# A change to a kernel

A Trainium2 kernel in raw Bass. Each change is traced through the code before it is run; then its result is given, and at the end why.

## The inputs

From the reference program:

~~~python
kernel_name = 'mk_seq_preln_d2_jaxref_r8_9b7748'
~~~

The reference program's inputs, by name, type and shape:

~~~text
L0_attn_x: float32 [1, 1024, 256]
L0_attn_Wq: float32 [256, 2048]
L0_attn_Wk: float32 [256, 2048]
L0_attn_Wv: float32 [256, 2048]
L0_attn_Wo: float32 [2048, 256]
L0_attn_betas: float32 [1, 16, 1, 128]
L0_ffn_gate_w: float32 [16, 256]
L0_ffn_w_gate_up: float32 [16, 256, 352]
L0_ffn_w_down: float32 [16, 176, 256]
L0_ffn_shared_gate_up: float32 [256, 704]
L0_ffn_shared_down: float32 [352, 256]
L1_attn_W_Q: float32 [256, 256]
L1_attn_W_K: float32 [256, 256]
L1_attn_W_V: float32 [256, 256]
L1_ffn_router_w: float32 [8, 256]
L1_ffn_gate_w: float32 [8, 176, 256]
L1_ffn_up_w: float32 [8, 176, 256]
L1_ffn_down_w: float32 [8, 256, 176]
~~~

## The kernel

This version passes the check below. Parts that the changes do not touch are left out, as marked.

~~~python
from contextlib import ExitStack
import concourse.bass as bass
from concourse import mybir
F32 = mybir.dt.float32
F32R = mybir.dt.float32r
BF16 = mybir.dt.bfloat16
I32 = mybir.dt.int32
ALU = mybir.AluOpType
ACT = mybir.ActivationFunctionType
AX = mybir.AxisListType
P = 128
T = 1024
D = 256
NT = T // P
KD = D // P
HALF = T // 2
TPH = NT // 2
EPS = 1e-5
H, DK, SEG = 16, 128, 64
NSEG = T // SEG
HQ = 4
NQ = H // HQ
GROUP = 2
MC = DK + 1
SCORE_SCALE = float(1.0 / DK ** 0.5)
GAMMA, SCALE_BASE = 0.96875, 64
# ... lines 27 to 34 left out
def table_columns(experts, picks):
    at, begin = {}, 0
    for name, n in (("upper", P), ("lane", P), ("full", NT), ("earlier", experts * experts),
                    ("block", blocks_of(experts, picks)), ("row", 1), ("tile", picks * NT),
                    ("spare", blocks_of(experts, picks)), ("rank", experts), ("one", 1), ("first", 1)):
        at[name] = begin, begin + n
        begin += n
    return at
def fr(ap):
    return ap.bitcast(F32)
class Norm:
# ... lines 46 to 63 left out
    def invert(self, pool, n, half):
        tiles = slice(half * TPH, (half + 1) * TPH)
# ... lines 66 to 68 left out
    def statistics(self, dve, n, half, loaded=None):
# ... lines 70 to 78 left out
        at = slice(half * TPH, (half + 1) * TPH)
        dve.tensor_scalar(self.var_eps[:, at], self.mean_var[:, at, 1], EPS, None, ALU.add)\
# ... lines 81 to 94 left out
    def high(self, act, n, half, banks):
        for k in range(KD):
            b = KD * half + k
            act.wait_ge(self.xT_done, 4 * n + b + 1)
            act.activation(self.xh[:, k, half * HALF:(half + 1) * HALF], banks[b][:, :], ACT.Copy)\
# ... lines 100 to 122 left out
class SharedTiles:
    def __init__(self, weights):
        self.weights = weights
        self.rows = [min(P, SHARED - j * P) for j in range(-(-SHARED // P))]
    def load(self, sp, stage, j, loaded):
        w, rows = self.weights, self.rows[j]
        gate = w["shared_gate_up"][:, j * P:j * P + rows]
        up = w["shared_gate_up"][:, SHARED + j * P:SHARED + j * P + rows]
        down = w["shared_down"][j * P:j * P + rows, :]
        for i, src in ((0, gate), (1, up)):
            dst = stage[:, i, :].rearrange("p (k n) -> p k n", k=KD)[:, :, 0:rows]
            sp.dma_start(dst, src.rearrange("(k p) n -> p k n", p=P)).then_inc(loaded, 16)
        sp.dma_start(stage[0:rows, 2, :], down).then_inc(loaded, 16)
# ... lines 136 to 143 left out
def delta_attention(nc, outer, norm, carried, x, ident, ident_ready, scratch, x_in, Wq, Wk, Wv, Wo, betas, mask_in,
                    place_in, next_tiles, signals):
    with ExitStack() as ctx:
# ... lines 147 to 154 left out
        L = [bank(f"local{i}") for i in range(2)]
# ... lines 156 to 158 left out
        w_high = [sb(f"w_high{i}", [P, KD, HQ * DK], F32R) for i in range(2)]
        w_low = [sb(f"w_low{i}", [P, KD, HQ * DK], F32R) for i in range(2)]
# ... lines 161 to 164 left out
        mask = sb("mask", [P, SEG])
        beta_t, beta_e = sb("beta_t", [P, H]), sb("beta_e", [P, H])
        beta, one_less_beta = sb("beta", [P, H]), sb("one_less_beta", [P, H])
        beta_q, one_less_q = sb("beta_q", [P, HQ]), sb("one_less_q", [P, HQ])
        start = sb("memory_start", [P, GROUP * MC])
        qT, kT = carried.space, sb("kT", [P, HQ, T])
        sqk = sb("sigma", [P, HQ, NT, 4, SEG])
        sk = [sb(f"sigma_k{i}", [P, HALF]) for i in range(2)]
        skt = sb("sigma_k_tokens", [P, HQ, NT, DK])
        v = sb("v", [P, NT, HQ * DK])
        read = sb("memory_reading", [P, 2, HQ, TPH, DK])
        att = sb("attT", [P, 2, HQ, HALF])
        mz = [sb(f"memory_copy{g}", [P, GROUP, MC]) for g in range(2)]
        nr = [sb(f"denominators{g}", [P, GROUP]) for g in range(2)]
        dl = [[sb(f"minus_delta{g}{par}", [P, GROUP, MC]) for par in range(2)] for g in range(2)]
        sm = sb("scores", [P, NT, SEG])
# ... lines 181 to 186 left out
        pTs = [x_space[:, (2 + i) * HALF:(3 + i) * HALF] for i in range(2)]
# ... lines 188 to 206 left out
        pT_ready, pTs_ready, bt_ready, bt_copied = (
# ... lines 208 to 213 left out
        norm.xn[0] = att[:, 0, :, :].rearrange("p h t -> p (h t)").rearrange("p (t d) -> p t d", d=D)
        norm_banks = [*A, *L]
        STAGES, STEPS = 2 * NQ, NSEG // 2
        early = SEG - SEG // NQ
# ... lines 218 to 233 left out
        def w_cols(w, turn):
            return w[:, bass.ts(turn, HQ * DK)].rearrange("(k p) n -> p k n", p=P)
        with nc.Block() as block:
            @block.sync
            def _(sp):
                x_tiles = x_in.rearrange("a (t p) n -> p (a t) n", p=P)
                for t in range(0, NT, 2):
                    sp.dma_start(x[:, t:t + 2, :], x_tiles[:, t:t + 2, :]).then_inc(x_loaded[t // 2], 16)
                sp.dma_start(w_staged[:, :, :], w_cols(Wq, 0)).then_inc(w_loaded, 16)
                sp.dma_start(mask[:, :], mask_in).then_inc(mask_loaded, 16)
                sp.dma_start(beta_t[:, :], betas).then_inc(beta_loaded, 16)
                def load_weights(w, turn, splits):
                    sp.wait_ge(low_done, splits)
                    sp.dma_start(w_staged[:, :, :], w_cols(w, turn)).then_inc(w_loaded, 16)
                def store_out(it, half, n):
                    tokens = scratch.rearrange("(b s q h m) d -> b s q h m d", b=2, s=STEPS, h=HQ, m=4)
                    sp.wait_ge(y_copied, n + 1)
                    for h in range(HQ):
                        sp.dma_start(tokens[half, :, bass.ds(it, 1), h, :, :],
                                     y_out[32 * h:32 * h + 32, :]).then_inc(y_stored, 16)
                for i, w in enumerate((Wk, Wv)):
                    sp.dma_start(at_start[i][:, :, :], w_cols(w, 0)).then_inc(start_loaded[i], 16)
                sp.dma_start(wo[:, :, :], Wo.rearrange("(i p) n -> p i n", p=P)).then_inc(wo_loaded, 16)
                load_weights(Wq, 0, 1)
                load_weights(Wk, 0, 4)
                def turn(it, first, last):
                    load_weights(Wv, it, 6 * it + 5)
                    if not first:
                        store_out(it - 1, 0, 2 * it - 2)
                    if not last:
                        load_weights(Wq, it + 1, 6 * it + 6)
                        load_weights(Wk, it + 1, 6 * it + 7)
                        load_weights(Wv, it + 1, 6 * it + 8)
                    if not first:
                        store_out(it - 1, 1, 2 * it - 1)
                    if not last:
                        load_weights(Wq, it + 1, 6 * it + 9)
                        load_weights(Wk, it + 1, 6 * it + 10)
                all_turns(sp, turn)
                sp.wait_ge(sigma_ready, 8 * STAGES)
                sp.dma_start(x[:, 0:TPH, :], x_tiles[:, 0:TPH, :]).then_inc(x_reloaded[0], 16)
                sp.wait_ge(sc_ready, 2 * STAGES)
                sp.dma_start(place[:, :, :], place_in).then_inc(place_loaded, 16)
                sp.wait_ge(y_stored, 64 * (STAGES - 2))
                of_segment = scratch.rearrange("(b t par r) d -> b par r t d", b=2, t=TPH, par=2)
                for par in range(2):
# ... lines 280 to 286 stand in the diff
                sp.dma_start(y_in[0], scratch.rearrange("(t p) d -> p t d", p=P)[:, 0:TPH, :]).then_inc(y_loaded[0], 16)
            @block.gpsimd
            def _(pool):
                pool.memset(ones[:, :], 1.0).then_inc(consts_set, 1)
                pool.memset(start[:, :], 0.0).then_inc(consts_set, 1)
                pool.wait_ge(consts_set, 2)
                pool.memset(start[:, :].rearrange("p (g c) -> p g c", g=GROUP)[:, :, DK:MC], -1.0 / DK)\
                    .then_inc(consts_set, 1)
                norm.set_power(pool)
                for half in range(2):
                    norm.invert(pool, 0, half)
                one = ones[:, 0:1].unsqueeze(2).to_broadcast([P, KD, DK])
                heads = [slice(h * DK, (h + 1) * DK) for h in range(HQ)]
                def split(i, n, start=None):
                    if start is not None:
                        pool.wait_ge(start_loaded[start], 16)
                        w_stage = at_start[start]
                    else:
                        pool.wait_ge(w_loaded, 16 * n - 32)
                        w_stage = w_staged
                    for of in heads:
                        last = pool.tensor_tensor(w_high[i][:, :, of], w_stage[:, :, of], one, ALU.mult)
                    last.then_inc(high_done, 1)
                    pool.wait_ge(high_done, n)
                    for of in heads:
                        last = pool.tensor_tensor(w_low[i][:, :, of], w_stage[:, :, of], fr(w_high[i][:, :, of]),
                                                  ALU.subtract)
                    last.then_inc(low_done, 1)
                def set_constants():
                    for g in range(2):
                        for par in range(2):
                            rows = slice(par * SEG, (par + 1) * SEG)
                            pool.wait_ge(consts_set, 3 + 2 * (2 * g + par))
                            pool.memset(dl[g][par][:, :, :], 0.0).then_inc(consts_set, 1)
                            pool.wait_ge(consts_set, 4 + 2 * (2 * g + par))
                            pool.memset(dl[g][par][rows, :, DK:MC], -1.0).then_inc(consts_set, 1)
                    pool.wait_ge(consts_set, 11)
                    pool.memset(probs[:, :, :], 0.0).then_inc(consts_set, 1)
                def shift_scores(n):
                    pool.wait_ge(max_ready, n + 1)
                    pool.tensor_tensor(sm[:, :, :], sm[:, :, :], mx[:, :].unsqueeze(2).to_broadcast([P, NT, SEG]),
                                       ALU.subtract).then_inc(shifted, 1)
                def probabilities(n, before=True):
                    pool.wait_ge(inv_ready, n + 1)
                    if before:
                        pool.wait_ge(pT_ready, 2 * n)
                    for par in range(2):
                        rows = slice(par * SEG, (par + 1) * SEG)
                        pool.tensor_tensor(probs[rows, :, par * SEG:(par + 1) * SEG], sm[rows, :, :],
                                           rs[rows, :].unsqueeze(2).to_broadcast([SEG, NT, SEG]), ALU.mult)\
# ... lines 337 to 367 left out
                with pool.Fori(0, STAGES - 3) as i:
                    stage(i + 1)
                stage(STAGES - 2, False, True, False)
                stage(STAGES - 1, False, False, False)
                norm.invert(pool, 1, 0)
            @block.tensor
            def _(pe):
# ... lines 375 to 384 left out
                def project(n, half, u, free=None, at_start=None):
# ... lines 386 to 398 left out
                    for k in range(KD):
                        if u < 8:
                            i, h = u // 4, u % 4
                            cols = slice(half * HALF, (half + 1) * HALF)
                            last = split3(pe, b[:, :],
                                          (w_high[i][:, k, h * DK:(h + 1) * DK], w_low[i][:, k, h * DK:(h + 1) * DK]),
                                          (xh[:, k, cols], xl[:, k, cols]), k == 0, k == KD - 1)
                        else:
                            j = half * TPH + u - 8
                            last = split3(pe, b[:, :], (xh[:, k, j * P:(j + 1) * P], xl[:, k, j * P:(j + 1) * P]),
                                          (w_high[0][:, k, :], w_low[0][:, k, :]), k == 0, k == KD - 1)
                    last.then_inc(proj_ready, 1)
                def turn_sigma_k(n, half, h, at_start=None):
                    b = A[SIGMA_K_BANK[h]] if at_start is None else at_start
                    if at_start is not None:
                        pass
                    elif h < 2:
                        pe.wait_ge(qk_copied, 8 * n + h + 7)
                    else:
                        pe.wait_ge(skt_copied, 4 * n + h)
                    pe.wait_ge(sigma_ready, 8 * n + h + 5)
                    for t in range(TPH):
                        last = pe.transpose(b[:, t * P:(t + 1) * P], sk[h % 2][:, t * P:(t + 1) * P], ident[:, :])
                    last.then_inc(skt_ready, 1)
                def seed(g):
                    pe.matmul(MM[g][:, 0:GROUP * MC], ident[:, :], start[:, :], start=True, stop=True,
                              skip_group_check=True).then_inc(upd_ready[g], 1)
                def read_memory(it, g, s):
                    pair, par = s // 2, s % 2
                    pe.wait_ge(mem_copied[g], 16 * it + s + 1)
                    for hh in range(GROUP):
                        last = pe.matmul(KQ[g][:, hh * MC:(hh + 1) * MC],
                                         sqk[:, GROUP * g + hh, pair, 2 * par:2 * par + 2, :], mz[g][:, hh, :],
                                         start=True, stop=True)
                    last.then_inc(kq_ready[g], 1)
                def update_memory(it, g, s):
                    pair, par = s // 2, s % 2
                    pe.wait_ge(dl_ready[g], 15 * it + s + 1)
                    for hh in range(GROUP):
                        last = pe.matmul(MM[g][:, hh * MC:(hh + 1) * MC], skt[:, GROUP * g + hh, pair, :],
                                         dl[g][par][:, hh, :], start=False, stop=True, skip_group_check=True)
                    last.then_inc(upd_ready[g], 1)
                def scores(n, half, pp):
                    for s in range(STEPS):
                        for hh in range(GROUP):
                            h, pair, par = GROUP * pp + hh, s // 2, s % 2
                            seg = slice((half * STEPS + s) * SEG, (half * STEPS + s + 1) * SEG)
                            at = (hh * TPH + pair) * SEG
                            last = pe.matmul(L[0][par * SEG:(par + 1) * SEG, at:at + SEG], qT[:, h, seg], kT[:, h, seg],
                                             start=True, stop=True)
                    last.then_inc(sc_ready, 1)
                def turn_probs(n, pp, hh):
# ... lines 451 to 462 stand in the diff
                        last = pe.transpose(L[READINGS_BANK[h]][:, t * P:(t + 1) * P], read[:, half, h, t, :], ident[:, :])
                    last.then_inc(at_ready, 1)
                def project_out(half, part):
                    rows = att[:, half, :, :].rearrange("p h t -> p (h t)")
                    for i in part:
                        last = pe.matmul(A[1][:, 0:D], rows[:, i::H], wo[:, i, :], start=(i == 0), stop=(i == H - 1))
                        if i == H - 1:
                            last.then_inc(wo_ready, 1)
                def slot(it, half, m, first, last):
                    n = 2 * it + half
                    ahead, behind = not (last and half), not (first and not half)
                    if m == 0:
                        if behind:
                            pe.wait_ge(bt_copied, 4 * n - 1)
                        scores(n, half, 0)
                    if m == 6:
                        if behind:
                            pe.wait_ge(att_ready, 4 * n - 1)
                        pe.wait_ge(masked, 2 * n + 1)
                        scores(n, half, 1)
                    if behind and m in READINGS_AT:
                        h = READINGS_AT[m]
                        if h == 0:
                            pe.wait_ge(bt_copied, 4 * n)
                            for g in range(2):
                                pe.wait_ge(read_ready[g], STEPS * n)
                        elif h == 2:
                            pe.wait_ge(masked, 2 * n + 1)
                        else:
                            pe.wait_ge(att_ready, 4 * n - 4 + (h + 1) // 2)
                        turn_reading(1 - half, h)
                    if m == 8:
                        pe.wait_ge(p_ready, 4 * n + 2)
                        pe.wait_ge(masked, 2 * n + 2)
                        turn_probs(n, 0, 0)
                        if behind:
                            pe.wait_ge(att_ready, 4 * n)
                        turn_probs(n, 0, 1)
                    if m == 12:
                        pe.wait_ge(p_ready, 4 * n + 4)
                        for hh in range(2):
# ... lines 504 to 511 stand in the diff
                                turn_sigma_k(n + 1, 1 - half, u)
                                continue
                            free = None
                            if u == 0:
                                free = v_copied, 4 * n + 4
                            elif u == 1:
                                free = (skt_copied, 4 * n + 4) if first else (y_copied, n - 1)
                            project(n + 1, 1 - half, u, free)
                    out_at = OUT_AT if ahead else LAST_OUT_AT
                    if behind and m in out_at:
                        if m == min(out_at):
                            pe.wait_ge(att_ready, 4 * n)
                            if ahead:
                                pe.wait_ge(skt_copied, 4 * n + 8)
                            else:
                                pe.wait_ge(y_copied, n - 1)
                        project_out(1 - half, out_at[m])
                def turn(it, first, last):
                    for half in range(2):
                        n = 2 * it + half
                        pe.wait_ge(sigma_ready, 8 * n + 8)
                        pe.wait_ge(skt_copied, 4 * n + 4)
                        for at in range(STEPS):
                            s = half * STEPS + at
                            read_memory(it, 0, s)
                            if s:
                                update_memory(it, 1, s - 1)
                            else:
                                seed(1)
                            slot(it, half, 2 * at, first, last)
                            read_memory(it, 1, s)
                            if s < NSEG - 1:
                                update_memory(it, 0, s)
                            elif not last:
                                seed(0)
                            slot(it, half, 2 * at + 1, first, last)
                norm.wait_split(pe, 0, 0)
                for i, (what, u) in enumerate(AT_START):
                    if i == 2:
                        norm.wait_split(pe, 0, 1)
                    if i >= 4:
                        wait_copied(*AT_START[i - 4])
                    if what == "turn":
                        turn_sigma_k(0, 0, u, norm_banks[i % 4])
                    else:
# ... lines 557 to 562 left out
                n = STAGES
                for h in range(HQ):
                    if h == 0:
                        pe.wait_ge(bt_copied, 4 * n)
# ... lines 567 to 575 left out
                pe.wait_ge(y_copied, STAGES)
                for t in range(TPH):
                    last = pe.matmul(L[t // 2][:, t % 2 * D:(t % 2 + 1) * D], place[:, t, :], y_out[:, :],
                                     start=True, stop=True)
                    if t % 2:
                        last.then_inc(placed, 1)
            @block.scalar
            def _(act):
                act.wait_ge(w_loaded, 16)
                act.activation(w_high[0][:, :, :], w_staged[:, :, :], ACT.Copy).then_inc(high_done, 1)
                for half in range(2):
                    norm.high(act, 0, half, norm_banks)
                act.wait_ge(beta_loaded, 16)
                act.activation(beta_e[:, :], beta_t[:, :], ACT.Exp, scale=-1.0).then_inc(beta_exp, 1)
                def copy_projection(n, half, u, at_start=None):
                    bank = A[PROJECT_BANK[u]] if at_start is None else at_start
                    act.wait_ge(proj_ready, 12 * n + u + 1)
                    if u < 8:
                        if u >= 2:
                            act.wait_ge(sigma_ready, 8 * n + u - 1)
                        act.activation(e[u % 2][:, :], bank[:, :], ACT.Exp)
                        act.activation((qT, kT)[u // 4][:, u % 4, half * HALF:(half + 1) * HALF], bank[:, :],
                                       ACT.Copy).then_inc(qk_copied, 1)
                    else:
                        act.activation(v[:, half * TPH + u - 8, :], bank[:, :], ACT.Copy).then_inc(v_copied, 1)
                def copy_sigma_k(n, half, h, at_start=None):
                    bank = A[SIGMA_K_BANK[h]] if at_start is None else at_start
                    act.wait_ge(skt_ready, 4 * n + h + 1)
                    act.activation(skt[:, h, half * TPH:(half + 1) * TPH, :],
                                   bank[:, :].rearrange("p (t c) -> p t c", t=TPH), ACT.Copy)\
                       .then_inc(skt_copied, 1)
                def copy_memory(it, g, n):
                    act.wait_ge(upd_ready[g], 16 * it + n + 1)
                    act.activation(mz[g][:, :, :], MM[g][:, 0:GROUP * MC].rearrange("p (h c) -> p h c", h=GROUP),
                                   ACT.Copy).then_inc(mem_copied[g], 1)
                def scale_reading(it, g, s):
                    half, pair, par = s // STEPS, s % STEPS // 2, s % 2
                    rows = slice(SEG, P) if par == 0 else slice(0, SEG)
                    act.wait_ge(nr_ready[g], 16 * it + s + 1)
                    for hh in range(GROUP):
                        last = act.activation(read[rows, half, GROUP * g + hh, pair, :],
                                              KQ[g][rows, hh * MC:hh * MC + DK], ACT.Copy, scale=nr[g][rows, hh:hh + 1])
                    last.then_inc(read_ready[g], 1)
                def exp_scores(n, pp):
                    act.wait_ge(shifted, 2 * n + pp + 1)
                    act.activation(sm[:, :, :], sm[:, :, :], ACT.Exp).then_inc(exp_ready, 1)
                def copy_probs(n, pp):
                    for hh in range(2):
# ... lines 624 to 634 stand in the diff
                    act.wait_ge(wo_ready, n + 1)
                    act.activation(y_out[:, :], A[1][:, 0:D], ACT.Copy).then_inc(y_copied, 1)
                def copy_ahead(it, half, m, last):
                    n = 2 * it + half
                    if not (last and half):
                        for what, u in AHEAD_AT.get(m - 1, ()):
                            (copy_sigma_k if what == "turn" else copy_projection)(n + 1, 1 - half, u)
                def slot(it, half, m, first, last):
                    n = 2 * it + half
                    if m == 0 and not first:
                        copy_out(n - 2, None)
                    if m in (4, 9):
                        exp_scores(n, m // 8)
                    if m in (9, 13):
                        copy_probs(n, (m - 9) // 4)
                    if m in (11, 15):
                        if m == 11 and not half:
                            act.wait_ge(beta_q_set, it + 1)
                        scale_local(n, half, (m - 11) // 4)
                def turn(it, first, last):
                    for half in range(2):
                        for at in range(STEPS):
                            s = half * STEPS + at
                            copy_ahead(it, half, 2 * at, last)
                            copy_memory(it, 1, s)
                            scale_reading(it, 0, s)
                            slot(it, half, 2 * at, first, last)
                            copy_ahead(it, half, 2 * at + 1, last)
                            if s < NSEG - 1:
                                copy_memory(it, 0, s + 1)
                            elif not last:
                                copy_memory(it, 0, NSEG)
                            scale_reading(it, 1, s)
                            slot(it, half, 2 * at + 1, first, last)
                for i, (what, u) in enumerate(AT_START):
                    (copy_sigma_k if what == "turn" else copy_projection)(0, 0, u, norm_banks[i % 4])
                copy_memory(0, 0, 0)
                all_turns(act, turn)
                copy_out(STAGES - 2)
                copy_out(STAGES - 1)
            @block.vector
            def _(dve):
                for half in range(2):
                    norm.statistics(dve, 0, half, x_loaded)
                for half in range(2):
# ... lines 680 to 691 left out
                def by_segment(t, par):
                    return t.rearrange("p (a b c) -> p a b c", b=2, c=SEG)[:, :, par, :]
                def sigma(n, half, u):
# ... lines 695 to 705 left out
                    for par in range(2):
                        block_at = 1 + par if i == 0 else 3 * par
                        out = sqk[:, h, half * TPH:(half + 1) * TPH, block_at, :]
                        if i:
                            last = dve.tensor_copy(out, by_segment(sk[h % 2][:, :], par))
                        else:
                            last = dve.scalar_tensor_tensor(out=out, in0=by_segment(natural, par), scalar=0.0,
                                                            in1=by_segment(e[u % 2][:, :], par), op0=ALU.max, op1=ALU.add)
                    last.then_inc(sigma_ready, 1)
                def step(it, g, s):
                    pair, par = s // 2, s % 2
                    rows = slice(par * SEG, (par + 1) * SEG)
                    dve.wait_ge(kq_ready[g], 16 * it + s + 1)
                    both = KQ[g][:, 0:GROUP * MC].rearrange("p (h c) -> p h c", h=GROUP)
                    dve.reciprocal(nr[g][:, :], both[:, :, DK]).then_inc(nr_ready[g], 1)
# ... lines 721 to 723 left out
                    for hh in range(GROUP):
                        h = GROUP * g + hh
                        last = dve.scalar_tensor_tensor(
                            out=dl[g][par][rows, hh, 0:DK], in0=KQ[g][rows, hh * MC:hh * MC + DK],
                            scalar=nr[g][rows, hh:hh + 1], in1=v[rows, pair, h * DK:(h + 1) * DK],
                            op0=ALU.mult, op1=ALU.subtract)
                    last.then_inc(dl_ready[g], 1)
                def mask_scores(n, before):
# ... lines 732 to 734 left out
                    dve.scalar_tensor_tensor(
                        out=sm[:, :, :], in0=L[0][:, :].rearrange("p (a c) -> p a c", a=NT), scalar=SCORE_SCALE,
                        in1=mask[:, :].unsqueeze(1).to_broadcast([P, NT, SEG]), op0=ALU.mult, op1=ALU.add)\
# ... lines 738 to 745 left out
                def add_reading(n, half, h):
                    dve.wait_ge(at_ready, 4 * n + h + 1)
                    src = L[READINGS_BANK[h]][:, :].rearrange("p (a b c) -> p a b c", b=2, c=SEG)
                    dst = att[:, half, h, :].rearrange("p (a b c) -> p a b c", b=2, c=SEG)
                    for par in range(2):
                        last = dve.scalar_tensor_tensor(
                            out=dst[:, :, par, :], in0=src[:, :, 1 - par, :], scalar=beta_q[:, h:h + 1],
                            in1=dst[:, :, par, :], op0=ALU.mult, op1=ALU.add)
                    last.then_inc(att_ready, 1)
                def set_beta(it):
                    dve.tensor_scalar(beta_q[:, :], beta[:, bass.ts(it, HQ)], 1.0, None, ALU.mult)
                    dve.tensor_scalar(one_less_q[:, :], one_less_beta[:, bass.ts(it, HQ)], 1.0, None, ALU.mult)\
# ... lines 758 to 773 left out
                def turn(it, first, last):
                    for half in range(2):
                        dve.wait_ge(v_copied, 8 * it + 4 * half + 4)
                        for at in range(STEPS):
                            for g in range(2):
                                step(it, g, half * STEPS + at)
                                slot(it, half, 2 * at + g, first, last)
# ... lines 781 to 787 left out
                for h in range(HQ):
                    add_reading(STAGES - 1, 1, h)
# ... lines 790 to 796 left out
                for par in range(2):
                    rows = slice(par * SEG, par * SEG + early)
                    dve.tensor_tensor(x[rows, TPH:NT, :], x[rows, TPH:NT, :], y_in[1][rows, :, :], ALU.add)\
# ... lines 800 to 802 left out
                for b in range(2):
                    dve.wait_ge(placed, b + 1)
                    at = slice(TPH + 2 * b, TPH + 2 * b + 2)
                    dve.tensor_tensor(x[:, at, :], x[:, at, :], L[b][:, :].rearrange("p (t d) -> p t d", d=D), ALU.add)
def sparse_layer(nc, outer, norm, carried, x, ident, ident_ready, tag, experts, picks, w, tiles=None, next_w=None,
                 out=None, signals=()):
    with ExitStack() as ctx:
# ... lines 810 to 815 left out
        E, K, KT = experts, picks, picks * NT
        NB = blocks_of(E, K)
        shared = tiles is not None
        units = 2 * len(tiles.rows) if shared else 0
        N = 1 if shared else 3
        BEHIND = 4 if out is None else 0
        RING, ROW = (4, D) if out is None else (8, 2 * D)
# ... lines 823 to 826 left out
        SLOTS = slice(COUNTS + (NT + 1) * E, COUNTS + (NT + 1) * E + 2 * NB)
        xh, xl = norm.xh, norm.xl
        rows = nc.dram_tensor(f"rows_{tag}", (T, ROW), F32).ap()
# ... lines 830 to 835 left out
        at = table_columns(E, K)
        def const(name):
            lo, hi = at[name]
# ... lines 839 to 859 left out
        before, begin = sb("before", [P, E, E]), sb("begin", [P, E])
# ... lines 861 to 916 left out
        with nc.Block() as block:
            @block.sync
            def _(sp):
# ... lines 920 to 922 left out
                if out is not None:
                    for half in range(2):
                        sp.dma_start(rows[half * HALF:(half + 1) * HALF, D:2 * D].rearrange("(t p) d -> p t d", p=P),
# ... lines 926 to 945 left out
            def _(pool):
                if shared:
# ... lines 948 to 955 left out
                    last = tiles.rows[2]
# ... lines 957 to 985 left out
                def gather(b):
                    pool.indirect_dma_start(
                        out=xs[b % RING][:, :], out_offset=None, in_=rows[:, :],
# ... lines 989 to 1016 left out
            def _(pe):
                pe.wait_ge(ident_ready, 2)
                norm.turn(pe, N, 0, acc)
                def logits(half):
                    if half == 0:
                        pe.wait_ge(router_split if shared else router_loaded, 1 if shared else 16)
                    if shared:
                        norm.wait_split(pe, N, half)
                    else:
                        pe.wait_ge(turned_done, KD * half + KD)
                    for t in range(half * TPH, (half + 1) * TPH):
                        tok = slice(t * P, (t + 1) * P)
                        if shared:
                            to = R[:, 2 * t * E:2 * (t + 1) * E]
                        else:
                            to = R[:, t * E:(t + 1) * E]
                        for k in range(KD):
                            if shared:
                                pe.matmul(to, xh[:, k, tok], router_split3[:, k, :, :].rearrange("p a e -> p (a e)"),
                                          start=k == 0, stop=False, skip_group_check=True)
                                last = pe.matmul(to[:, 0:E], xl[:, k, tok], router_split3[:, k, 0, :],
                                                 start=False, stop=k == KD - 1, skip_group_check=True)
                            else:
                                last = pe.matmul(to, turned[:, k, tok], router[:, k, :], start=k == 0, stop=k == KD - 1)
                    last.then_inc(l_ready, 1)
                def project(n, i):
                    q, half = n // 2, n % 2
                    count, cols = tiles.rows[q], slice(half * HALF, (half + 1) * HALF)
# ... lines 1045 to 1050 left out
                    for k in range(KD):
                        of = slice(k * P, k * P + count)
# ... lines 1053 to 1058 left out
                def down(n):
                    q, half = n // 2, n % 2
                    count = tiles.rows[q]
                    pe.wait_ge(hl_done, n + 1)
                    d = (w_high[q][0:count, 2, :], w_low[q][0:count, 2, :])
                    for t in range(TPH):
                        tok = slice(t * P, (t + 1) * P)
# ... lines 1066 to 1103 left out
                        last = pe.transpose(XT[b % 2][:, k * P:(k + 1) * P], xs[b % RING][:, k * P:(k + 1) * P],
                                            ident[:, :])
                    last.then_inc(xt_ready, 1)
                def block_gate_up(b, first):
                    pe.wait_ge(xt_copied, b + 1)
                    if b >= 2:
                        pe.wait_ge(block_gated, b - 1)
                    for k in range(KD):
                        last = pe.matmul(GU[b % 2][:, 0:2 * INTER], xT[b % 2][:, k, :],
                                         flat[:, bass.ds(first + k * 2 * INTER, 2 * INTER)],
                                         start=k == 0, stop=k == KD - 1)
                    last.then_inc(gu_ready, 1)
                def turn_hidden(b):
                    pe.wait_ge(block_gated, b + 1)
                    if b >= 2:
                        pe.wait_ge(ht_copied, b - 1)
                    for k in range(KD):
                        last = pe.transpose(HT[b % 2][:, k * P:(k + 1) * P], h[b % 2][:, k * P:(k + 1) * P], ident[:, :])
                    last.then_inc(ht_ready, 1)
                def block_down(b, first):
                    pe.wait_ge(ht_copied, b + 1)
                    if b >= 2:
                        pe.wait_ge(y_copied, b - 1)
                    for k, count in enumerate((P, INTER - P)):
                        last = pe.matmul(Y[b % 2][:, 0:D], hT[b % 2][0:count, k, :],
                                         flat[0:count, bass.ds(first + 4 * INTER + k * D, D)],
                                         start=k == 0, stop=k == 1)
                    last.then_inc(y_ready, 1)
                if shared:
                    norm.wait_split(pe, N, 0)
                    project(0, 0)
                    norm.turn(pe, N, 1, acc)
                    project(0, 1)
                    logits(0)
                    logits(1)
                    gate_up(1)
                    down(0)
                    count_tokens()
                    gate_up(2)
                    down(1)
                    gate_up(3)
                    down(2)
                    gate_up(4)
                    number_slots()
                    down(3)
                    gate_up(5)
# ... lines 1150 to 1157 stand in the diff
                def find_weights(b):
                    return pe.value_load(weight_at[b:b + 1, 0:1], min_val=0, max_val=(E - 1) * WIDE)
                if out is not None:
                    number_shares()
                turn_rows(0)
                turn_rows(1)
                if shared:
                    down(5)
                pe.wait_ge(experts_ready, 1)
                firsts = {b: find_weights(b) for b in range(2)}
                pe.wait_ge(weights_loaded, 16 * E)
                for b in range(NB + 2):
                    if b < NB:
                        block_gate_up(b, firsts[b])
                    if b + 2 < NB:
                        firsts[b + 2] = find_weights(b + 2)
                        turn_rows(b + 2)
                    if shared and b == 1:
                        pe.wait_ge(added, 4)
                    if 0 <= b - 1 < NB:
                        turn_hidden(b - 1)
                    if b >= 2:
                        block_down(b - 2, firsts[b - 2])
            @block.scalar
            def _(act):
                def store_rows(half):
                    act.wait_ge(norm.xn_done, NT * N + (half + 1) * TPH)
                    act.dma_start(rows[half * HALF:(half + 1) * HALF, 0:D].rearrange("(t p) d -> p t d", p=P),
                                  norm.xn[N][:, half * TPH:(half + 1) * TPH, :]).then_inc(rows_stored, 16)
                def silu(n):
                    half, count = n % 2, tiles.rows[n // 2]
                    act.wait_ge(g_ready, n + 1)
                    act.activation(sg[half][0:count, :], G[0:count, :], ACT.Silu).then_inc(silu_done, 1)
                def high(n):
                    half, count = n % 2, tiles.rows[n // 2]
                    act.wait_ge(h1_done, n + 1)
                    if n >= 2:
                        act.wait_ge(down_done, n - 1)
                    act.activation(h_high[half][0:count, :], ht[half][0:count, :], ACT.Copy).then_inc(hh_done, 1)
                def copy_turned(half):
                    for k in range(KD):
                        b = KD * half + k
                        act.wait_ge(norm.xT_done, 4 * N + b + 1)
                        act.activation(turned[:, k, half * HALF:(half + 1) * HALF], acc[b][:, :], ACT.Copy)\
                           .then_inc(turned_done, 1)
                if shared:
                    act.wait_ge(carried.tile_loaded[0], 48)
                    act.activation(w_high[0][:, :, :], stage[0][:, :, :], ACT.Copy).then_inc(high_done, 1)
# ... lines 1206 to 1221 left out
                def copy_rows(b):
# ... lines 1223 to 1225 left out
                    act.activation(xT[b % 2][:, :, :], XT[b % 2][:, 0:D].rearrange("p (k c) -> p k c", k=KD), ACT.Copy)\
# ... lines 1227 to 1232 left out
                def copy_result(b):
# ... lines 1234 to 1236 left out
                    act.activation(ys[b % RING][:, :], Y[b % 2][:, 0:D], ACT.Copy).then_inc(y_copied, 1)
# ... lines 1238 to 1251 left out
            def _(dve):
# ... lines 1253 to 1340 left out
                def hidden(n):
                    half, count = n % 2, tiles.rows[n // 2]
# ... lines 1343 to 1346 left out
                def hidden_low(n):
                    half, count = n % 2, tiles.rows[n // 2]
# ... lines 1349 to 1452 left out
def retention(nc, outer, norm, carried, x, ident, ident_ready, tables, decay_in, join_last):
    with ExitStack() as ctx:
# ... lines 1455 to 1471 left out
        att = [sb(f"att{i}", [P, T - i * P]) for i in range(NT)]
# ... lines 1473 to 1482 left out
        with nc.Block() as block:
# ... lines 1484 to 1514 left out
            def _(pe):
                pe.wait_ge(ident_ready, 2)
                norm.turn(pe, 2, 0, B[0:4])
                def project(u):
# ... lines 1519 to 1521 left out
                    cols = slice(half * HALF, (half + 1) * HALF)
# ... lines 1523 to 1556 left out
                def output(i):
                    pe.wait_ge(v_copied, 4)
                    pe.wait_ge(att_done, chunks_to[i])
                    for j in range(i, NT):
                        last = pe.matmul(B[4 + j // 2][:, j % 2 * D:(j % 2 + 1) * D], att[i][:, (j - i) * P:(j - i + 1) * P],
# ... lines 1562 to 1570 left out
            def _(act):
                act.wait_ge(w_loaded[0], 16)
                act.activation(w_high[0][:, :, :], w_stage[0][:, :, :], ACT.Copy).then_inc(high_done, 1)
                for half in range(2):
                    norm.high(act, 2, half, B[0:4])
                def high(u):
                    qk, half = units[u]
                    act.wait_ge(turn_done, 2 * u + 2)
                    act.activation(qk_high[qk][:, :, half * HALF:(half + 1) * HALF], turned[u % 2][:, :, :], ACT.Copy)\
                       .then_inc(qk_high_done, 1)
                def copy_v(b):
                    act.wait_ge(v_ready, 2 * b + 2)
                    act.activation(v[:, 2 * b:2 * b + 2, :], B[4 + b][:, :].rearrange("p (t d) -> p t d", t=2), ACT.Copy)\
# ... lines 1584 to 1593 left out
            def _(dve):
# ... lines 1595 to 1601 left out
                def products(u):
                    qk, half = units[u]
                    cols = slice(half * HALF, (half + 1) * HALF)
# ... lines 1605 to 1612 left out
                def low(u):
                    qk, half = units[u]
                    cols = slice(half * HALF, (half + 1) * HALF)
# ... lines 1616 to 1626 left out
                def decay_scores(i):
                    for n, (tile, c, w) in enumerate(chunks):
                        if tile == i:
                            dve.wait_ge(s_ready, n + 1)
                            at = c - i * P
                            dve.tensor_tensor(att[i][:, at:at + w], B[n % 4][:, 0:w], decay[:, at:at + w], ALU.mult)\
# ... lines 1633 to 1675 left out
def routing_table(np, experts, picks):
# ... lines 1677 to 1690 left out
    at = table_columns(experts, picks)
    return np.concatenate([parts[n] for n in at], axis=1)
def shape_constants(np):
    s = np.arange(P)[:, None] % SEG
    tables = {"causal_mask": np.where(np.arange(SEG)[None, :] <= s, 0.0, -LARGE)}
    row, per_turn = np.arange(P), SEG // NQ
    head, segment, m = row // 32, row % 32 // 4, row % 4
    place = np.zeros((P, TPH, P))
    place[row, segment // 2, segment % 2 * SEG + (NQ - 1) * per_turn + 4 * head + m] = 1.0
# ... lines 1700 to 1702 left out
    scale = scale_vec[:, None] ** (pos / np.float32(SCALE_BASE))[None, :]
    angle = pos[None, :] * (np.float32(1) / np.float32(10000) ** (pair / np.float32(P)))[:, None]
    for name, sc in (("q", scale), ("k", np.float32(1) / scale)):
# ... lines 1706 to 1711 left out
def layouts(np, inputs):
# ... lines 1713 to 1717 left out
    a["betas_by_head"] = np.asarray(inputs["L0_attn_betas"]).reshape(H, DK).T
# ... lines 1719 to 1722 left out
    for n, gate_up, down in ((0, gate_up0, down0), (1, gate_up1, down1)):
        e = gate_up.shape[0]
        rows = np.zeros((e, 2, P, D), np.float32)
        rows.reshape(e, 2 * P, D)[:, 0:INTER] = down
        a[f"experts{n}"] = np.concatenate([
            gate_up.reshape(e, KD, P, 2 * INTER).transpose(0, 2, 1, 3).reshape(e, P, KD * 2 * INTER),
            rows.transpose(0, 2, 1, 3).reshape(e, P, 2 * D)], axis=2)
# ... lines 1730 to 1744 left out
~~~

## The check

Each version is built for the chip and then run in the instruction-level simulator with its race detector on. The run must end, and the outputs must be finite and agree with the reference within bounds. A version can fail by a data race, a semaphore race, a deadlock, NaN or inf, wrong values, a read of memory that it has not written, or a refusal by the build. The simulator fills memory that was never written with NaN and refuses most reads of bytes that still belong to an earlier tile.

## Change 1, to the kernel above

~~~diff
--- before.py
+++ after.py
@@ -280,7 +280,7 @@
                     sp.dma_start(y_in[1][par * SEG:par * SEG + early, :, :], of_segment[1, par, 0:early, :, :])\
                       .then_inc(y_loaded[1], 16)
                 next_tiles.load_first(sp, carried)
-                sp.wait_ge(bt_ready, 4 * STAGES)
+                sp.wait_ge(bt_ready, 2 * STAGES)
                 sp.dma_start(x[:, TPH:NT, :], x_tiles[:, TPH:NT, :]).then_inc(x_reloaded[1], 16)
                 store_out(NQ - 1, 0, STAGES - 2)
                 sp.wait_ge(y_stored, 64 * (STAGES - 1))
@@ -451,12 +451,16 @@
                     for t in range(TPH):
                         last = pe.transpose(L[hh][:, t * P:(t + 1) * P], probs[:, hh * TPH + t, :], ident[:, :])
                     last.then_inc(pT_ready, 1)
-                def local(n, half, pp, hh):
-                    h = GROUP * pp + hh
-                    pe.wait_ge(pTs_ready, 4 * n + h + 1)
-                    for t in range(TPH):
-                        last = pe.matmul(L[hh][:, t * P:(t + 1) * P], v[:, half * TPH + t, h * DK:(h + 1) * DK],
-                                         pTs[hh][:, t * P:(t + 1) * P], start=True, stop=True)
+                def local(n, half, pp):
+                    pe.wait_ge(pTs_ready, 4 * n + GROUP * pp + GROUP)
+                    for hh in range(GROUP):
+                        h = GROUP * pp + hh
+                        for t in range(TPH):
+                            for par in range(2):
+                                rows, at = slice(par * SEG, (par + 1) * SEG), (hh * TPH + t) * SEG
+                                last = pe.matmul(L[par][:, at:at + SEG], v[rows, half * TPH + t, h * DK:(h + 1) * DK],
+                                                 pTs[hh][rows, t * P + par * SEG:t * P + (par + 1) * SEG],
+                                                 start=True, stop=True)
                     last.then_inc(bt_ready, 1)
                 def turn_reading(half, h):
                     for t in range(TPH):
@@ -504,8 +508,7 @@
                             pe.wait_ge(bt_copied, 4 * n + hh + 1)
                             turn_probs(n, 1, hh)
                     if m in (10, 14):
-                        for hh in range(2):
-                            local(n, half, (m - 10) // 4, hh)
+                        local(n, half, (m - 10) // 4)
                     if ahead:
                         for what, u in AHEAD_AT.get(m, ()):
                             if what == "turn":
@@ -624,11 +627,15 @@
                         act.wait_ge(pT_ready, 4 * n + 2 * pp + hh + 1)
                         act.activation(pTs[hh][:, :], L[hh][:, :], ACT.Copy).then_inc(pTs_ready, 1)
                 def scale_local(n, half, pp):
-                    for hh in range(2):
-                        h = GROUP * pp + hh
-                        act.wait_ge(bt_ready, 4 * n + h + 1)
-                        act.activation(att[:, half, h, :], L[hh][:, :], ACT.Copy, scale=one_less_q[:, h:h + 1])\
-                           .then_inc(bt_copied, 1)
+                    act.wait_ge(bt_ready, 2 * n + pp + 1)
+                    for par in range(2):
+                        for hh in range(GROUP):
+                            h = GROUP * pp + hh
+                            last = act.activation(
+                                att[:, half, h, :].rearrange("p (t a c) -> p t a c", a=2, c=SEG)[:, :, par, :],
+                                L[par][:, hh * TPH * SEG:(hh + 1) * TPH * SEG].rearrange("p (t c) -> p t c", c=SEG),
+                                ACT.Copy, scale=one_less_q[:, h:h + 1])
+                        last.then_inc(bt_copied, 1)
                 def copy_out(n, first=False):
                     if not first:
                         act.wait_ge(y_stored, 64 * n)
@@ -1150,8 +1157,8 @@
                     down(4)
                     pe.wait_ge(silu_done, units)
                 else:
+                    logits(0)
                     norm.turn(pe, N, 1, acc)
-                    logits(0)
                     logits(1)
                     count_tokens()
                     number_slots()
~~~

### Trace

1. The diff, in order.
 - SP: the wait before the reload of `x[:, TPH:NT, :]` goes from `4 * STAGES` to `2 * STAGES` on `bt_ready`.
 - PE `local`: one call per (n, pp) covers both heads and both parities. It writes PSUM `L[par]`, reads 64-row slices of `v` and `pTs[hh]`, and increments `bt_ready` once.
 - PE slot: one call at m = 10 and m = 14.
 - ACT `scale_local`: one `bt_ready` wait, four activations from `L[par]` into strided `att`, and two `bt_copied` increments.
 - `sparse_layer`, unshared branch: `logits(0)` moves ahead of `norm.turn(pe, N, 1, acc)`. It touches `R`, `turned`, `acc`, `turned_done` and `l_ready`.

2. `bt_ready` counts. Each `local` ends in one `last.then_inc(bt_ready, 1)`. With two calls per n, the values after n = 0 are 1 and 2. After a middle n = 3 the value is 8, and after n = STAGES-1 = 7 it is 16. ACT waits `2 * n + pp + 1`: 1, 2 at n = 0; 7, 8 at n = 3; 15, 16 at n = 7. SP waits 2*8 = 16, the last value. An unreachable or premature threshold is excluded among the printed waits.

3. Does SP's reload still follow every read of `pTs`? `pTs` is `x_space[:, (2 + i) * HALF:(3 + i) * HALF]`, columns 1024 to 2047. `x[:, 4:8, :]` with D = 256 is the same range. The last reader is `local(7, 1, 1)`. Its increment sits on its last matmul, and the Trainium skill, TensorE page, states that MATMULs complete in program order. Count 16 therefore covers all reads, and the ACT writes of `pTs` precede them through `pTs_ready`.

4. Arithmetic of `local`. Pool writes `probs[rows, :, par * SEG:(par + 1) * SEG]` only, and the rest is set by `pool.memset(probs[:, :, :], 0.0)`. The matrix is thus block diagonal: queries on rows, keys on columns. After the transpose, `pTs[hh]` has keys on partitions and queries at `t * P + q`. The old K = 128 product added zeros from the other segment. The new one multiplies `v[rows, half * TPH + t, h * DK:(h + 1) * DK]`, [64 keys, 128 channels], with [64 keys, 64 queries], giving [128, 64]. The key rows agree on both operands, and both start at partition 0 or 64. No contribution is dropped except exact zeros.

5. Output columns. `at = (hh * TPH + t) * SEG`: hh = 0, t = 0 gives 0; hh = 0, t = 3 gives 192; hh = 1, t = 0 gives 256; hh = 1, t = 3 gives 448, ending at 512. That is one full 2 KiB bank of fp32. ACT reads `hh * TPH * SEG:(hh + 1) * TPH * SEG`, 0:256 and 256:512, viewed as [128, 4, 64]. The destination `(t a c)` with a = 2, c = 64 makes t = 4 from 512 columns, and index par gives [128, 4, 64] at token `t * 128 + par * 64 + c`. Shapes and token order match, and the scale is indexed by `h` as before. ACT reads PSUM and writes SBUF, which is legal.

6. Row tiles: par 0 uses array rows 0 to 63 and par 1 rows 64 to 127, back to back. Could they hit one bank at once? The Trainium skill, PSUM page, says two TensorE writes from different row tiles of one tiling mode into one bank x quadrant collide. Here par 0 always goes to `L[0]` and par 1 always to `L[1]`, for every hh and t. The pair of banks keeps the tiles apart. The neighbours of other row shape just ahead of `local` are the 128-row transposes into L. `local` waits `pTs_ready` 4n + 2pp + 2, and that needs ACT to have read both transposed banks, so those transposes are complete.

7. Flags: every matmul has `start=True, stop=True` and none accumulates. Clearing the bank's bits therefore leaves the finished data of earlier column blocks intact.

8. Freeing before the overwrite. The old code wrote `L[hh]` after its own `pTs` wait. The new code may write L[1] with hh = 0 data while ACT still reads L[1] for `pTs[1]`. For pp = 0, n = 0 the wait is 0 + 0 + 2 = 2, and `pTs_ready` reaches 2 only after the copy from `L[1]`. At pp = 1 it is 4, and for n = 7 it is 30 and 32. Both banks are drained. `pe.wait_ge(pTs_ready, 4 * n + GROUP * pp + GROUP)` closes it.

9. `bt_copied` counts. ACT adds one per par, two per call, four per n, the old total. The meaning of an odd value changes from "head 0 copied" to "par 0 copied for both heads", which is bank L[0] read out.
 - m = 12: PE waits `4 * n + hh + 1`, then `turn_probs(n, 1, hh)` writes L[hh]. At hh = 0, L[0] is free; at hh = 1, L[1] is.
 - m = 0: the wait 4n-1 comes before `scores`, which writes only `L[0]`. At n = 1, value 3 is reached after the par 0 activations of pp = 1, so L[0] is free.
 - Readings with h == 0 wait 4n, where all of `att` for n-1 is written.
 The increment is on the second of two ACT instructions. The ScalarE queue is stated to be strict FIFO, and both activations use the same engine and bank, so the increment at completion of the later one stands for the pair, as in `scale_reading`.

10. Could DVE read half-written `att`? `add_reading` waits `at_ready`. PE raises that only after the `bt_copied, 4 * n` wait for h = 0, provided h = 0 comes first in `READINGS_AT`, whose line is left out. The tail has the same wait at `h == 0`. An odd count would have been a hazard for heads 2 and 3, but the printed waits use the full 4n. The left-out DVE lines around `set_beta` cannot be judged.

11. `pTs` reuse. `copy_probs(n, 1)` overwrites `pTs[hh]` after `pT_ready` of `turn_probs(n, 1, hh)`, which follows `bt_copied` >= 4n + hh + 1. That follows ACT's `bt_ready` wait at 2n + 1, so all sixteen matmuls of the pp = 0 call are finished. Across n the same ACT wait precedes in ACT order.

12. Deadlock over the merged call? PE at m = 10 needs `pTs_ready` 4n + 2, which ACT supplies at m = 9. ACT at m = 11 needs `bt_ready` 2n + 1 from PE at m = 10. PE at m = 12 needs ACT's m = 11. At m = 13/14/15 the pattern repeats. The old second `local` needed the same 4n + 2, so nothing is waited for in an earlier slot than before.

13. The move of `logits(0)`. It waits `router_loaded` 16 and `turned_done` KD = 2. ACT raises `turned_done` in `copy_turned(0)` after `norm.xT_done` 4N + 1 and 4N + 2, which the first `norm.turn(pe, N, 0, acc)` supplies, as half 0 uses `acc[0]` and `acc[1]`. Half 1 needs 4N + 3 and 4N + 4, from the turn now behind. Would ACT do half 1 first? The call order is left out, but a half 1 copy first would make `turned_done` >= 2 mean half 1, against the guard `KD * half + KD` already used. `store_rows` waits `xn_done`, not a PE count. No cycle shows.

14. Banks for that move. `logits(0)` writes `R`, whose definition is left out. Formerly it followed turn 1 with only `turned_done` 2, so overlap of R with `acc[2]` or `acc[3]` would already have been unguarded. Overlap with `acc[0:2]` is drained by the same wait. Each `to` group closes at k = KD - 1 before turn 1 issues. `l_ready` counts still come as half 0, then half 1.

15. Weighing. The riskiest new access is the pair of 64-row matmul streams into `L[par]`. It is closed by the bank index following par and by the `pTs_ready` wait for both heads. The counters agree at every printed wait, and the block-diagonal mathematics is preserved. The remaining doubt is in left-out waits on `bt_copied` and the ACT order in the sparse layer. The forecast is a pass.

Verdict before the run: it passes the check (chance of passing: 88 in 100).

### Result

The version passed the check. It also gave the right result on a Trainium2 chip.

## Why change 1 passed

A near version deadlocked:

~~~text
DeadlockException: Deadlock detected!
simulate(): machine quiescent with 32 timeline(s) still parked — deadlock:
  core 0 I-215: parked on SemWait { wait: SyncWait { sync_type: semaphore, id: 161, ant_name: Some("local_ready"), wait_mode: sem_ge_imm, wait_value: Some(32), wait_reg: None }, receive_overhead_ns: 0 }
  core 0 I-2733: parked on SemWait { wait: SyncWait { sync_type: semaphore, id: 166, ant_name: Some("out_copied"), wait_mode: sem_ge_imm, wait_value: Some(8), wait_reg: None }, receive_overhead_ns: 29 }
[cut]
~~~

From that version to this one:

~~~diff
--- before.py
+++ after.py
@@ -281,5 +281,5 @@
                       .then_inc(y_loaded[1], 16)
                 next_tiles.load_first(sp, carried)
-                sp.wait_ge(bt_ready, 4 * STAGES)
+                sp.wait_ge(bt_ready, 2 * STAGES)
                 sp.dma_start(x[:, TPH:NT, :], x_tiles[:, TPH:NT, :]).then_inc(x_reloaded[1], 16)
                 store_out(NQ - 1, 0, STAGES - 2)
~~~

The easiest place to break was the count on `bt_ready`. The merged `local` ends in one `last.then_inc(bt_ready, 1)` and runs twice per n, so over n = 0 to 7 the semaphore ends at 16 instead of 32. `sp.wait_ge(bt_ready, 2 * STAGES)` asks for 16, so the wait can be met, and only after the last read of `pTs`.

The near version differs in that line alone and asks for `4 * STAGES` = 32. Its message shows a timeline parked on "local_ready" at 32, likely this wait. SP then never reaches `store_out(NQ - 1, 0, STAGES - 2)`. Six earlier stores, each 4 x 16, leave `y_stored` at 384. `copy_out(STAGES - 2)` needs 384 and passes, but `copy_out(STAGES - 1)` needs 448. So `y_copied` stops at 7, and `pe.wait_ge(y_copied, STAGES)` is likely the second parked wait, "out_copied" at 8.

The deciding rule comes from the code and the message: a wait value must be reachable by the increments that remain. For the matmuls, the PSUM page's rule on row tiles is met because `L[par]` keeps each row tile in its own bank.

The trace in hindsight. The forecast was right. Step 2 decided it: two increments per n, 16 at the end, equal to the SP threshold; step 3 showed that 16 also covers the last `pTs` read. Steps 6, 8 and 9 close the row tiles, the drained banks and the new meaning of odd `bt_copied` values. Steps 10, 13 and 14 rest partly on left-out lines: `READINGS_AT`, the waits near `set_beta`, ACT's call order and the definition of `R`; step 3 also relies on the unprinted `x_space`. The pass settles these doubts for this kernel in the simulator, and the chip run gave the right result.

To carry over. When several calls are merged into one that increments a semaphore once, recount every wait on that semaphore, including one on another engine far from the merged code, against the new final value and the last access it must cover.
